# Context loads moved to the sync queue with six buffers, the projection loop unrolled, and expert-weight and fill transfers rescheduled

A Trainium2 kernel in raw Bass, reviewed for correctness before it was run.

## The reference

~~~python
import numpy as np
import jax
import jax.numpy as jnp
def _softmax(x, axis=-1):
    return jax.nn.softmax(x, axis=axis)
def _gelu(x):
    return jax.nn.gelu(x, approximate=True)
def _silu(x):
    return jax.nn.silu(x)
def _sigmoid(x):
    return jax.nn.sigmoid(x)
def _layernorm(x, axis=-1, eps=1e-05):
    m = jnp.mean(x, axis=axis, keepdims=True)
    v = jnp.var(x, axis=axis, keepdims=True)
    return (x - m) / jnp.sqrt(v + eps)
def _scatter_add(tgt, idx, src, axis=0):
    return tgt.at[idx].add(src)
def _segment_sum(src, seg, n):
    return jax.ops.segment_sum(src, seg, n)
kernel_name = 'mk_flamingo_gated_d1_seqx_r8_65349a'
def setup_inputs(seed: int=0):
    np.random.seed(seed)
    _w = jnp.asarray
    def _rec_inputs():
        import jax
        import jax.numpy as jnp
        _rk = jax.random.key(seed)
        x = 7.22e-05 + 1 * jax.random.normal(jax.random.fold_in(_rk, 1), (32, 128, 128), jnp.float32)
        _lenS = 128 - jax.random.randint(jax.random.fold_in(_rk, 7), (32,), 0, max(1, 128 // 4) + 1, jnp.int32)
        _lenS2 = 128 - jax.random.randint(jax.random.fold_in(_rk, 8), (32,), 0, max(1, 128 // 4) + 1, jnp.int32)
        _ctx_1024P = jax.random.normal(jax.random.fold_in(_rk, 11), (32, 16, 128), jnp.float32)
        _ctx_1024c = jax.random.dirichlet(jax.random.fold_in(_rk, 511), 0.3 * jnp.ones((16,), jnp.float32), (32, 128))
        _ctx_1024t = jnp.einsum('bsk,bkd->bsd', _ctx_1024c, _ctx_1024P)
        _ctx_1024t = _ctx_1024t * jax.lax.rsqrt(jnp.mean(jnp.square(_ctx_1024t)) + 1e-12) * 0.953939
        ctx_1024 = 4.13588e-05 + 0.999923 * (_ctx_1024t + 0.3 * jax.random.normal(jax.random.fold_in(_rk, 611), (32, 128, 128), jnp.float32))
        _validS = jnp.arange(128)[None, :] < _lenS[:, None]
        _validS2 = jnp.arange(128)[None, :] < _lenS2[:, None]
        _causal = jnp.tril(jnp.ones((128, 128), dtype=bool))
        mask_BxS2_ff0 = jnp.where(jnp.ones((32, 128), dtype=bool), 0.0, -1000000000.0).astype(jnp.float32)
        _g = jax.random.normal(jax.random.fold_in(_rk, 9001), (2, 1), jnp.float32)
        _g = jnp.sign(_g) * jnp.maximum(jnp.abs(_g), 1.0) + (_g == 0) * 1.0
        g_xattn = _g[0]
        g_ffn = _g[1]
        return (x, ctx_1024, mask_BxS2_ff0, g_xattn, g_ffn)
    x, ctx_1024, mask_BxS2_ff0, g_xattn, g_ffn = _rec_inputs()
    def _L0_xattn_setup():
        import jax, jax.numpy as jnp
        import numpy as np
        B, S, D, H = (4, 256, 128, 16)
        DK = D // H
        WINDOW = 32
        GLOBAL = 16
        NEG_INF = float(np.finfo(np.float32).min)
        def local_window_mask(seq_len, window, global_tokens):
            i = jnp.arange(seq_len)[:, None]
            j = jnp.arange(seq_len)[None, :]
            is_global = (i < global_tokens) | (j < global_tokens)
            out_of_window = jnp.abs(i - j) > window
            return jnp.where(out_of_window & ~is_global, NEG_INF, 0.0).astype(jnp.float32)
        key = jax.random.key(seed)
        ks = jax.random.split(key, 8)
        std = 1.0 / np.sqrt(D)
        return {'q': jax.random.normal(ks[0], (B, S, D), jnp.float32), 'k': jax.random.normal(ks[1], (B, S, D), jnp.float32), 'v': jax.random.normal(ks[2], (B, S, D), jnp.float32), 'attn_mask': jnp.zeros((B, S), jnp.float32), 'wq': jax.random.normal(ks[3], (D, D), jnp.float32) * std, 'bq': jnp.zeros((D,), jnp.float32), 'wk': jax.random.normal(ks[4], (D, D), jnp.float32) * std, 'bk': jnp.zeros((D,), jnp.float32), 'wv': jax.random.normal(ks[5], (D, D), jnp.float32) * std, 'bv': jnp.zeros((D,), jnp.float32), 'wo': jax.random.normal(ks[6], (D, D), jnp.float32) * std, 'bo': jnp.zeros((D,), jnp.float32)}
    _L0_xattn_all = _L0_xattn_setup()
    _L0_xattn_in = {k: v for k, v in _L0_xattn_all.items() if k in ('wq', 'bq', 'wk', 'bk', 'wv', 'bv', 'wo', 'bo')}
    del _L0_xattn_all
    def _L0_ffn_setup():
        import jax, jax.numpy as jnp
        import numpy as np
        TOP_K = 2
        key = jax.random.key(seed)
        ks = jax.random.split(key, 5)
        B, T, D, F, E = (4, 256, 128, 512, 8)
        s = 0.02
        return {'x': jax.random.normal(ks[0], (B, T, D), jnp.float32), 'gate_w': jax.random.normal(ks[1], (D, E), jnp.float32) * s, 'w1': jax.random.normal(ks[2], (E, D, F), jnp.float32) * s, 'w3': jax.random.normal(ks[3], (E, D, F), jnp.float32) * s, 'w2': jax.random.normal(ks[4], (E, F, D), jnp.float32) * s}
    _L0_ffn_all = _L0_ffn_setup()
    _L0_ffn_in = {k: v for k, v in _L0_ffn_all.items() if k in ('gate_w', 'w1', 'w3', 'w2')}
    del _L0_ffn_all
    return {'x': x, 'ctx_1024': ctx_1024, 'mask_BxS2_ff0': mask_BxS2_ff0, 'g_xattn': g_xattn, 'g_ffn': g_ffn, 'L0_xattn_wq': _L0_xattn_in['wq'], 'L0_xattn_bq': _L0_xattn_in['bq'], 'L0_xattn_wk': _L0_xattn_in['wk'], 'L0_xattn_bk': _L0_xattn_in['bk'], 'L0_xattn_wv': _L0_xattn_in['wv'], 'L0_xattn_bv': _L0_xattn_in['bv'], 'L0_xattn_wo': _L0_xattn_in['wo'], 'L0_xattn_bo': _L0_xattn_in['bo'], 'L0_ffn_gate_w': _L0_ffn_in['gate_w'], 'L0_ffn_w1': _L0_ffn_in['w1'], 'L0_ffn_w3': _L0_ffn_in['w3'], 'L0_ffn_w2': _L0_ffn_in['w2']}
def reference(x, ctx_1024, mask_BxS2_ff0, g_xattn, g_ffn, L0_xattn_wq, L0_xattn_bq, L0_xattn_wk, L0_xattn_bk, L0_xattn_wv, L0_xattn_bv, L0_xattn_wo, L0_xattn_bo, L0_ffn_gate_w, L0_ffn_w1, L0_ffn_w3, L0_ffn_w2):
    import jax
    import jax.numpy as jnp
    def _L0_xattn_ref(q, k, v, attn_mask, wq, bq, wk, bk, wv, bv, wo, bo):
        import jax, jax.numpy as jnp
        import numpy as np
        B, S, D, H = (4, 256, 128, 16)
        DK = D // H
        WINDOW = 32
        GLOBAL = 16
        NEG_INF = float(np.finfo(np.float32).min)
        def local_window_mask(seq_len, window, global_tokens):
            i = jnp.arange(seq_len)[:, None]
            j = jnp.arange(seq_len)[None, :]
            is_global = (i < global_tokens) | (j < global_tokens)
            out_of_window = jnp.abs(i - j) > window
            return jnp.where(out_of_window & ~is_global, NEG_INF, 0.0).astype(jnp.float32)
        b, s, d = q.shape
        Q = (q @ wq + bq).reshape(b, s, H, DK).transpose(0, 2, 1, 3)
        K = (k @ wk + bk).reshape(b, s, H, DK).transpose(0, 2, 1, 3)
        V = (v @ wv + bv).reshape(b, s, H, DK).transpose(0, 2, 1, 3)
        scale = 1.0 / np.sqrt(DK)
        scores = jnp.einsum('bhqd,bhkd->bhqk', Q, K) * scale
        scores = scores + attn_mask[:, None, None, :]
        scores = scores + local_window_mask(s, WINDOW, GLOBAL)[None, None, :, :]
        probs = jax.nn.softmax(scores, axis=-1)
        out = jnp.einsum('bhqk,bhkd->bhqd', probs, V)
        out = out.transpose(0, 2, 1, 3).reshape(b, s, d)
        return out @ wo + bo
    def _L0_ffn_ref(x, gate_w, w1, w3, w2):
        import jax, jax.numpy as jnp
        import numpy as np
        TOP_K = 2
        logits = jnp.einsum('btd,de->bte', x, gate_w)
        probs = jax.nn.softmax(logits, axis=-1)
        expert_weights, expert_indices = jax.lax.top_k(probs, TOP_K)
        expert_weights = expert_weights / expert_weights.sum(-1, keepdims=True)
        E = w1.shape[0]
        out = jnp.zeros_like(x)
        for i in range(E):
            wi = jnp.where(expert_indices == i, expert_weights, 0.0).sum(-1)
            h = jax.nn.silu(jnp.einsum('btd,df->btf', x, w1[i])) * jnp.einsum('btd,df->btf', x, w3[i])
            out = out + jnp.einsum('btf,fd->btd', h, w2[i]) * wi[..., None]
        return out
    x = x + jnp.tanh(g_xattn[0]) * _L0_xattn_ref(_layernorm(x, axis=-1), ctx_1024, ctx_1024, mask_BxS2_ff0, L0_xattn_wq, L0_xattn_bq, L0_xattn_wk, L0_xattn_bk, L0_xattn_wv, L0_xattn_bv, L0_xattn_wo, L0_xattn_bo)
    x = x + jnp.tanh(g_ffn[0]) * _L0_ffn_ref(_layernorm(x, axis=-1), L0_ffn_gate_w, L0_ffn_w1, L0_ffn_w3, L0_ffn_w2)
    return x
_drawn_inputs = setup_inputs
def setup_inputs(seed=0):
    import zlib
    import numpy as np
    out = dict(_drawn_inputs(seed))
    spreads = {'L0_xattn_bq': (0.0, 0.42),
     'L0_xattn_bk': (0.0, 0.8),
     'L0_xattn_bv': (0.0, 0.1),
     'L0_xattn_bo': (0.0, 0.1)}
    factors = {'L0_ffn_gate_w': 8.0, 'L0_ffn_w1': 7.887, 'L0_ffn_w3': 7.858, 'L0_ffn_w2': 7.857}
    for name, (base, spread) in spreads.items():
        noise = np.random.default_rng([zlib.crc32(name.encode()), seed]).standard_normal(out[name].shape)
        drawn = base * np.exp(spread * noise) if base else spread * noise
        out[name] = jnp.asarray(drawn.astype(out[name].dtype))
    for name, factor in factors.items():
        out[name] = (out[name] * factor).astype(out[name].dtype)
    return out
~~~

## The kernel before

This version passed the check below.

Parts that the change does not touch are left out, as marked.

~~~python
from contextlib import ExitStack
import numpy as np
import concourse.bass as bass
from concourse import mybir
P = 128
F32 = mybir.dt.float32
BF16 = mybir.dt.bfloat16
I32 = mybir.dt.int32
U32 = mybir.dt.uint32
ALU = mybir.AluOpType
ACT = mybir.ActivationFunctionType
AX = mybir.AxisListType
H = 16
WINDOW, GLOBAL = 32, 16
MASKED = -1e36
EPS = 1e-5
PARTS = 3
def build(nc, x, ctx_in, mask_in, g_xattn, g_ffn, wq, bq, wk, bk, wv, bv, wo, bo, gate_w, w1, w3, w2, out):
    B, S, D = x.shape
    E, _, F = w1.shape
    assert S == P and D == P
    DK = D // H
    T = B * S
    GB = 4
    NG = B // GB
    GT = GB * S
    FC = F // P
    SCALE = float(1.0 / np.sqrt(DK))
    QUART = S // 4
    ROWS_W = QUART + 1
    WIN_AT = (0, 2 * QUART)
    UNIT_AT = tuple(at + ROWS_W + n * DK for at in WIN_AT for n in range(PARTS))
    ROWS_K = WIN_AT[0] + ROWS_W + PARTS * DK
    ROWS_M = WIN_AT[1] + ROWS_W + PARTS * DK
    ROWS_X = ROWS_M + PARTS
    assert WINDOW == QUART and 2 * GLOBAL == QUART and ROWS_K + PARTS <= WIN_AT[1] and ROWS_X <= P
    PRODUCTS = tuple((i, 2 * PARTS - 1 - j) for n in range(PARTS, 0, -1) for i, j in zip(range(n), reversed(range(n))))
    HB = GB
    NB = H // HB
    VW = DK + 1
    NT = 2 * T // P + E - 1
    CAP = T + P
    XW = D + 2
    X_IDX, X_GATE = D, D + 1
    EARLY = NG - 3
    SURE = -((E * (P - 1) - 2 * EARLY * GT) // P)
    RING = 12
    YRING = 4
    mask_d = nc.dram_tensor("mask_parts_scratch", (PARTS, T), BF16, kind="Internal").ap()
    rows_d = nc.dram_tensor("expert_rows_scratch", (E * CAP + E * P, XW), F32, kind="Internal").ap()
    y_d = nc.dram_tensor("choices_scratch", (2 * T + 2 * E * P, D), F32, kind="Internal").ap()
    with ExitStack() as stack:
        def sb(name, shape, dt=F32):
            return stack.enter_context(nc.sbuf_tensor(name, shape, dt))
        def sem(name):
            return stack.enter_context(nc.semaphore(name))
        ps1 = stack.enter_context(nc.psum_tensor("ps_max_scores", [P, 2, 512], F32))
        ps2 = stack.enter_context(nc.psum_tensor("ps_scores", [P, NB, 512], F32))
        psm = stack.enter_context(nc.psum_tensor("ps_values", [P, 512], F32))
        psy = stack.enter_context(nc.psum_tensor("ps_out", [P, 512], F32))
        early = ExitStack()
        def sb_early(name, shape, dt=F32):
            return early.enter_context(nc.sbuf_tensor(name, shape, dt))
# ... lines 64 to 79 left out
        EW = 2 * F + FC * D
# ... lines 81 to 112 left out
        qs = [sb(f"qs{u}", [P, H, GT], BF16) for u in range(2)]
        ks = [sb(f"ks{u}", [P, H, GT], BF16) for u in range(2)]
        pT = sb("pT", [P, H, S])
        npart = sb("npart", [P, P // H, H], BF16)
        oh_sum = sb("oh_sum", [P, E], BF16)
        idx_f = sb("idx_f", [P, 2, GB])
        XCH = 4
        x_loaded = [sem(f"x_loaded{i}") for i in range(XCH)]
        proj_loaded = sem("proj_loaded")
        by_dim_ready = sem("by_dim_ready")
        small_loaded = sem("small_loaded")
        w_loaded = sem("w_loaded")
        ctx_loaded = [sem(f"ctx_loaded{u}") for u in range(2)]
        ident_ready = sem("ident_ready")
        pool_step = sem("pool_step")
        var_ready = sem("var_ready")
        std_ready = sem("std_ready")
        gates_ready = sem("gates_ready")
        xn_written = sem("xn_written")
        xn_turned = sem("xn_turned")
        ctx_turned = sem("ctx_turned")
        turned_copied = sem("turned_copied")
        qk_done = sem("qk_done")
        qk_copied = sem("qk_copied")
        v_done = sem("v_done")
# ... lines 138 to 146 left out
        win_step = sem("win_step")
        win_ready = sem("win_ready")
        fixed_zeroed = sem("fixed_zeroed")
        fixed_loaded = sem("fixed_loaded")
        fixed_ready = sem("fixed_ready")
        rstd_ready = sem("rstd_ready")
        shift_ready = sem("shift_ready")
        WIN_SPANS = 10
        var_stats = sem("var_stats")
        PROJ = 3 + 2
        SMALL = 7
        ctx_v = ctx_in.rearrange("b s d -> s b d")
        STEADY = (NG - 2) // 2
        LOADS = 2 * len(PRODUCTS) + 1
        STAY_ROWS = ((WIN_AT[0], ROWS_W), (ROWS_K, WIN_AT[1] + ROWS_W))
        TILE_COPIES = 2 * len(STAY_ROWS) + 1
        HT = GT // 2
        qk_loaded = [[sem(f"qk_loaded{u}{p}") for p in range(2)] for u in range(2)]
        def load_half(sp, g, p):
            u, at = g % 2, slice(p * HT, (p + 1) * HT)
            for n in range(len(PRODUCTS)):
                for side in range(2):
                    sp.dma_start((qs, ks)[side][u][UNIT_AT[n]:UNIT_AT[n] + DK, :, at],
                                 parts[:, g, PRODUCTS[n][side], at]).then_inc(qk_loaded[u][p], 16)
            sp.dma_start(ks[u][ROWS_K:ROWS_K + PARTS, :, at],
                         mask_d[:, g * GT + p * HT:g * GT + (p + 1) * HT].unsqueeze(1).to_broadcast([PARTS, H, HT]))\
                .then_inc(qk_loaded[u][p], 16)
        def ps_qk(g, u):
            if isinstance(g, int) and g == NG - 1:
                return ps2[:, 0:2]
            return ps2[:, 2:4] if u == 0 else ps1
        def part(g, n):
            return parts[:, g, n:2 * PARTS - n:2 * PARTS - 1 - 2 * n]
        def project_sync(sp):
            x_v = x.rearrange("b s d -> s b d")
            for i in range(XCH):
                n = B // XCH
                sp.dma_start(xs[:, i * n:(i + 1) * n], x_v[:, i * n:(i + 1) * n]).then_inc(x_loaded[i], 16)
                if i == 0:
                    for u in range(2):
                        sp.dma_start(cg[:, u], ctx_v[:, u * GB:(u + 1) * GB]).then_inc(ctx_loaded[u], 16)
                elif i == 1:
                    sp.wait_ge(win_ready, WIN_SPANS + 2)
                    sp.wait_ge(fixed_zeroed, 1)
                    for n in range(2):
                        sp.dma_start(fixed[WIN_AT[n]:WIN_AT[n] + ROWS_W], win[:, n]).then_inc(fixed_loaded, 16)
                    for side, row in enumerate((ROWS_K, ROWS_M)):
                        sp.dma_start(fixed[row:row + PARTS, side], signs[:, side]).then_inc(fixed_loaded, 16)
            for side, (tile, rows) in enumerate(((qs, STAY_ROWS), (ks, STAY_ROWS + ((ROWS_M, ROWS_X),)))):
                sp.wait_ge(fixed_ready, side + 1)
                for lo, hi in rows:
                    sp.dma_start(tile[1][lo:hi], tile[0][lo:hi]).then_inc(tile_copied, 16)
            sp.wait_ge(tile_copied, 16 * TILE_COPIES)
            for g in range(2):
                sp.wait_ge(parts_ready, g + 1)
                sp.wait_ge(mpart_stored, 16)
                for p in range(2):
                    load_half(sp, g, p)
        def window_rows(pool):
            half = QUART - GLOBAL
            spans = ((0, 0, GLOBAL, half, True), (0, 0, 3 * QUART, QUART, False),
                     (1, 0, QUART, QUART, False), (1, 0, 2 * QUART, QUART, True),
                     (0, 1, 2 * QUART, QUART, True), (0, 1, QUART, QUART, False),
                     (1, 1, 3 * QUART, QUART, False), (1, 1, GLOBAL, half, True))
            pool.memset(fixed[:], 0.0).then_inc(fixed_zeroed, 1)
            pool.memset(win[:], 0.0).then_inc(win_step, 1)
            pool.wait_ge(win_step, 1)
            for x, n, col, count, below in spans:
                pool.memset(win[:, n, x, col:col + count], (1.0, MASKED)[x]).then_inc(win_step, 1)
            for col, count in ((GLOBAL, half), (3 * QUART, QUART)):
                pool.memset(win[:, 0, 1, col:col + count], MASKED).then_inc(win_step, 1)
            pool.wait_ge(win_step, 1 + len(spans) + 2)
            for x, n, col, count, below in spans:
                span, place = win[:, n, x, col:col + count], col % QUART
                if below:
                    pool.affine_select(out=span, in_=span, compare_op=ALU.is_ge, fill=0.0, base=-1 - place,
                                       pattern=[[-1, count]], channel_multiplier=1).then_inc(win_ready, 1)
                else:
                    pool.affine_select(out=span, in_=span, compare_op=ALU.is_ge, fill=0.0, base=place,
                                       pattern=[[1, count]], channel_multiplier=-1).then_inc(win_ready, 1)
            span = win[:, 0, 1, GLOBAL:QUART]
            pool.affine_select(out=span, in_=span, compare_op=ALU.is_ge, fill=0.0, base=0,
                               pattern=[[0, half]], channel_multiplier=-1).then_inc(win_ready, 1)
            span = win[:, 0, 1, 3 * QUART:]
            pool.affine_select(out=span, in_=span, compare_op=ALU.is_ge, fill=0.0, base=-QUART,
                               pattern=[[0, QUART]], channel_multiplier=1).then_inc(win_ready, 1)
            for n, value in enumerate((1.0, -1.0)):
                pool.memset(signs[:, n], value).then_inc(win_ready, 1)
        def project_gpsimd(pool):
            pool.memset(ident[:], 0.0).then_inc(pool_step, 1)
            pool.memset(ident_b[:], 0.0).then_inc(pool_step, 1)
            pool.wait_ge(pool_step, 2)
# ... lines 239 to 287 left out
        def project_scalar(act):
            for n, src in (("q", wq), ("k", wk), ("v", wv)):
                act.dma_start(w_sb[n][:], src).then_inc(proj_loaded, 16)
            act.dma_start(bq_col[:], bq.rearrange("(h d a) -> d h a", d=DK, a=1), allow_slow_non_contiguous=True)\
                .then_inc(proj_loaded, 16)
# ... lines 293 to 309 left out
            def copy_turned(g, u):
                act.wait_ge(ctx_turned, g + 1)
                nc.scalar.copy(ctxT[:, u], ps2[:, 1]).then_inc(turned_copied, 1)
                act.wait_ge(xn_turned, g + 1)
                nc.scalar.copy(xnT[:, u], ps2[:, 0]).then_inc(turned_copied, 1)
            def first_part(g, u):
                act.wait_ge(qk_done, g + 1)
                for s, b in enumerate((bqs_col, bk_col)):
                    ins = nc.scalar.activation(parts[:, g, (0, 2 * PARTS - 1)[s]], ps_qk(g, u)[:, s], ACT.Identity,
                                               bias=b[:, 0:1])
                ins.then_inc(qk_copied, 1)
            def normalise(g, u):
                act.wait_ge(shift_ready, g // 2 + 1)
                if g >= 2:
                    act.wait_ge(xn_turned, g - 1)
                for j in range(GB):
                    b = g * GB + j
                    nc.scalar.activation(xn[:, u, j], xs[:, b], ACT.Identity, bias=shift[:, b:b + 1],
                                         scale=rstd[:, b:b + 1]).then_inc(xn_written, 1)
            def load_ctx(g, u):
                act.dma_start(cg[:, u], ctx_v[:, (g + 2) * GB:(g + 3) * GB]).then_inc(ctx_loaded[u], 16)
            normalise(0, 0)
            normalise(1, 1)
            std(1)
            act.wait_ge(gates_ready, 1)
            copy_turned(0, 0)
            load_ctx(0, 0)
            copy_turned(1, 1)
            load_ctx(1, 1)
            normalise(2, 0)
            first_part(0, 0)
            act.wait_ge(mpart_ready, 1)
            act.dma_start(mask_d.rearrange("a (b s) -> b a s", s=S), mpart[:]).then_inc(mpart_stored, 16)
            copy_turned(2, 0)
            std(2)
            load_ctx(2, 0)
            normalise(3, 1)
            first_part(1, 1)
            copy_turned(3, 1)
            std(3)
            load_ctx(3, 1)
            normalise(4, 0)
            first_part(2, 0)
            act.wait_ge(small_loaded, 16 * SMALL)
            nc.scalar.activation(tg[:], gates[:], ACT.Tanh).then_inc(gates_ready, 1)
            for g in range(3, NG - 2):
                copy_turned(g + 1, (g + 1) % 2)
                if g + 3 < NG:
                    load_ctx(g + 1, (g + 1) % 2)
                normalise(g + 2, g % 2)
                first_part(g, g % 2)
            copy_turned(NG - 1, 1)
            return first_part
        def project_vector(dve):
            def statistics(i):
                n = B // XCH
                dve.wait_ge(x_loaded[i], 16)
                for b in range(i * n, (i + 1) * n):
                    nc.vector.bn_stats(stats[:, b], xs[:, b]).then_inc(var_stats, 1)
                dve.wait_ge(var_stats, (2 * i + 1) * n)
                for b in range(i * n, (i + 1) * n):
# ... lines 371 to 374 left out
            def invert(i):
# ... lines 376 to 379 left out
                nc.vector.scalar_tensor_tensor(out=shift[:, i * n:(i + 1) * n], in0=mv[:, i * n:(i + 1) * n, 0],
                                               scalar=-1.0, in1=rstd[:, i * n:(i + 1) * n],
                                               op0=ALU.mult, op1=ALU.mult).then_inc(shift_ready, 1)
            def fix(side):
                to = (qs, ks)[side][0][0:ROWS_X].rearrange("p h (b s) -> p (h b) s", s=S)
                nc.vector.tensor_copy(to, fixed[0:ROWS_X, side].unsqueeze(1).to_broadcast([ROWS_X, H * GB, S]))\
# ... lines 386 to 393 left out
            def split(g, u):
# ... lines 395 to 398 left out
                for s, b in enumerate((bqs_col, bk_col)):
                    ins = nc.vector.scalar_tensor_tensor(
                        out=qkf[:, u, s], in0=ps_qk(g, u)[:, s], scalar=b[:, 0:1],
                        in1=parts[:, g, (0, 2 * PARTS - 1)[s]], op0=ALU.add, op1=ALU.subtract)
                ins.then_inc(split1, 1)
                dve.wait_ge(split1, g * 2 + 1)
                nc.vector.tensor_copy(part(g, 1), qkf[:, u]).then_inc(split1, 1)
# ... lines 406 to 408 left out
            statistics(1)
            dve.wait_ge(fixed_loaded, 16 * 4)
            fix(0)
            invert(1)
            fix(1)
            statistics(2)
            dve.wait_ge(small_loaded, 16 * SMALL)
            for g in range(NG - 2):
                split(g, g % 2)
                bias_v(g)
                if g < 2:
                    invert(g + 2)
                if g == 0:
                    statistics(3)
            return bias_v, split
        def project_tensor(pe):
            def turn(g, u, half):
                if not (isinstance(g, int) and g == 0):
                    pe.wait_ge(turned_copied, g * 2)
                pe.wait_ge(ctx_loaded[u], half * 16 + 16)
                for j in range(GB):
                    ins = nc.tensor.transpose(ps2[:, 1, j * P:(j + 1) * P], cg[:, u, j], ident[:])
                ins.then_inc(ctx_turned, 1)
                pe.wait_ge(xn_written, (g + 1) * GB)
                for j in range(GB):
                    ins = nc.tensor.transpose(ps2[:, 0, j * P:(j + 1) * P], xn[:, u, j], ident[:])
                ins.then_inc(xn_turned, 1)
            def project(g, u):
                pe.wait_ge(turned_copied, g * 2 + 2)
                if not (isinstance(g, int) and (g < 2 or g == NG - 1)):
                    pe.wait_ge(split1, 2 * g - 3)
                bank = ps_qk(g, u)
                nc.tensor.matmul(bank[:, 0], w_by_dim["q"][:], xnT[:, u], start=True, stop=True)
                nc.tensor.matmul(bank[:, 1], w_by_dim["k"][:], ctxT[:, u], start=True, stop=True).then_inc(qk_done, 1)
                if not (isinstance(g, int) and g == 0):
                    pe.wait_ge(v_copied, g)
                for j in range(GB):
                    ins = nc.tensor.matmul(psm[:, j * P:(j + 1) * P], ctxT[:, u, j * P:(j + 1) * P],
                                           w_sb["v"][:], start=True, stop=True)
                ins.then_inc(v_done, 1)
            pe.wait_ge(ident_ready, 2)
            turn(0, 0, 0)
            turn(1, 1, 0)
            pe.wait_ge(proj_loaded, 16 * PROJ)
            pe.wait_ge(by_dim_ready, 2)
            project(0, 0)
            turn(2, 0, 1)
            project(1, 1)
            with pe.Fori(1, STEADY) as it:
                for u in range(2):
                    g = it * 2 + u
                    turn(g + 1, 1 - u, it + u)
                    project(g, u)
            return turn, project
        rmax = sb("rmax", [P, H])
        nmax = sb("nmax", [P, H])
        npT = sb("npT", [PARTS * H, 2, S], BF16)
        vst = sb("vst", [P, 2, H, VW])
        oT = sb("oT", [P, HB * P])
        rden = sb("rden", [P, H])
        attn = sb("attn", [P, H, DK])
        attnT = sb("attnT", [P, S])
        st2 = sb("st2", [P, GB, 6])
        mv2 = sb("mv2", [P, GB, 2])
        rstd2 = sb("rstd2", [P, GB])
        shift2 = sb("shift2", [P, GB])
# ... lines 475 to 530 left out
        AHEAD = 3
        UNROLL = 2 * GB
        LOOPS = B // UNROLL - 2
# ... lines 534 to 537 left out
        QW = P // HB
        ps_on = psm[:].rearrange("p (h v) -> p h v", v=QW)
        class At:
            def __init__(self, it, c):
                self.it, self.c = it, c
                self.b = it * UNROLL + c
# ... lines 544 to 573 left out
        def route(at, phase):
            g = Group(at, 2 if phase == 4 else 1)
            return g if at.j == phase % GB and g.exists() else None
        def stand_alone(eng):
            eng.sem_inc(wait_passed[eng is nc.gpsimd], 1)
        AFTER = At(B // UNROLL - 1, UNROLL)
        LAST = Group(AFTER, 1)
        LATE = 20
        COUNTED = B - 2 * GB + 1
        PLANNING = (COUNTED + 1, COUNTED + 2, COUNTED + 4, COUNTED + 5)
        def attend_sync(sp):
            def load_expert(e):
                sp.dma_start(w_sb_all[:, e, 0:F], w1[e]).then_inc(w_loaded, 16)
                sp.dma_start(w_sb_all[:, e, F:2 * F], w3[e]).then_inc(w_loaded, 16)
                sp.dma_start(w_sb_all[:, e, 2 * F:].rearrange("p (c d) -> p c d", d=D),
                             w2[e].rearrange("(c f) d -> f c d", f=P)).then_inc(w_loaded, 16)
            def expert_when_loaded(g):
                for p in range(2):
                    sp.wait_ge(qk_loaded[g % 2][p], (g // 2 + 1) * (16 * LOADS))
                load_expert(g)
            expert_when_loaded(0)
            expert_when_loaded(1)
            for g in range(2, NG):
                sp.wait_ge(parts_ready, g + 1)
                for p in range(2):
                    sp.wait_ge(scored, ((g - 2) * GB + (p + 1) * (GB // 2)) * NB)
                    load_half(sp, g, p)
                expert_when_loaded(g)
                if g == 3:
                    sp.wait_ge(fill_ready, 1)
                    for e in range(E):
                        sp.dma_start(rows_d[E * CAP + e * P:E * CAP + (e + 1) * P], fill[:, E + e])\
                            .then_inc(fill_stored, 16)
        def attend_tensor(pe, turn_group, project_group):
            def middle(bank):
                return nc.tensor.matmul(bank.rearrange("p (h s) -> p h s", s=S)[:, :, QUART:3 * QUART],
                                        ident_b[:], wmask[:],
                                        start=False, stop=True)
            def score_max(at, banks=range(NB)):
                col = at.j * S
                if at.j % 2 == 0 and 0 in banks:
                    pe.wait_ge(qk_loaded[at.u][at.j // 2], at.turn * (16 * LOADS) + 16 * LOADS)
                for n in banks:
                    if n == 1 and at.is_past(AHEAD):
                        routed(at.plus(-AHEAD))
                    if at.is_past(1) or n >= 2:
# ... lines 620 to 633 left out
            def turn_max(at):
# ... lines 635 to 637 left out
                if at.is_past(4):
                    pe.wait_ge(res_done, at.b - 3)
                nc.tensor.transpose(ps_np, npart[:].rearrange("p a h -> p (a h)"), ident_b[:]).then_inc(npart_turned, 1)
            def score(at):
                col = at.j * S
                pe.wait_ge(nmax_loaded[at.c % 2], at.half * 16 + 16)
                if at.is_past(1):
                    pe.wait_ge(exp_done, at.b * 2)
                for n in range(NB):
# ... lines 647 to 651 left out
                    middle(bank).then_inc(scored, 1)
            def values(at, half):
                if half == 0:
                    pe.wait_ge(vst_ready, at.b + 1)
                    if at.is_past(1):
                        pe.wait_ge(attn_ready, at.b)
                    else:
                        pe.wait_ge(zeroed, 1)
                pe.wait_ge(exp_done, at.b * 2 + (half + 1))
                for n in range(half * (NB // 2), (half + 1) * (NB // 2)):
                    for j in range(HB):
# ... lines 663 to 665 left out
                if half == 1:
                    ins.then_inc(pv_done, 1)
            def turn_values(at):
                pe.wait_ge(oT_ready, at.b + 1)
                for n in range(NB):
                    ins = nc.tensor.transpose(psm[:, n * P:(n + 1) * P], oT[:, n * P:(n + 1) * P], ident[:])
                ins.then_inc(o_turned, 1)
            def turn_attn(at):
                pe.wait_ge(attn_ready, at.b + 1)
                if at.is_past(1):
                    pe.wait_ge(res_done, at.b)
                if at.plus(3).exists():
                    pe.wait_ge(npT_ready, at.b + 4)
                nc.tensor.transpose(ps_aT, attn[:].rearrange("p h d -> p (h d)"), ident[:]).then_inc(attn_turned, 1)
            def project(at):
                pe.wait_ge(attnT_ready, at.b + 1)
                nc.tensor.matmul(ps_y, attnT[:], w_sb["o"][:], start=True, stop=True).then_inc(out_done, 1)
            def turn_rows(r):
                pe.wait_ge(xr_ready, (r.g + 1) * GB)
                for j in range(GB):
                    ins = nc.tensor.transpose(psy[:, j * P:(j + 1) * P], xr[:, r.u, 0, j, 0:D], ident[:])
                ins.then_inc(xr_turned, 1)
            def logits(r):
                pe.wait_ge(xrT_ready, r.g + 1)
                for j in range(GB):
                    ins = nc.tensor.matmul(ps_l[:, j * E:(j + 1) * E], xrT[:, j * P:(j + 1) * P], gate_sb[:],
                                           start=True, stop=True)
                ins.then_inc(logits_done, 1)
            def ranks(r):
                pe.wait_ge(oh_ready, r.g + 1)
# ... lines 696 to 704 left out
            def count(bank, groups):
                pe.wait_ge(oh_summed, groups + 1)
                nc.tensor.matmul(bank[:, 0:E], ones_b[:], oh_sum[:], start=True, stop=True).then_inc(counted, 1)
            def after(part):
                if part == 0:
                    turn_values(AFTER.plus(-1))
# ... lines 711 to 714 left out
                else:
                    project(AFTER.plus(-1))
            def late(t):
                if t == 4:
                    pe.wait_ge(res_done, B)
# ... lines 720 to 750 left out
                if ahead.exists():
                    score_max(ahead, range(2, 3))
                if at.is_past(1) and last.exists():
                    if (r := route(at, 2)):
                        pe.wait_ge(xrT_ready, r.g + 1)
                    turn_attn(last)
                if at.exists():
                    values(at, 1)
                if ahead.exists():
                    score_max(ahead, range(3, 4))
                if at.is_past(1) and last.exists():
                    project(last)
            turn_group(NG - 1, 1, NG // 2 - 1)
            project_group(NG - 2, 0)
            project_group(NG - 1, 1)
            pe.wait_ge(split1, 2 * NG - 5)
            score_max(At(0, 0))
            score_max(At(0, 1))
            turn_max(At(0, 0))
            score_max(At(0, 2))
            turn_max(At(0, 1))
            pe.wait_ge(split1, 2 * NG - 1)
            batches(pe, step)
            return after, late
        def attend_scalar(act, first_part):
            def copy_max(at):
                act.wait_ge(npart_turned, at.b + 1)
                if at.is_past(2):
                    act.wait_ge(nmax_loaded[at.c % 2], at.half * 16)
                nc.scalar.copy(npT[:, at.c % 2], ps_np[0:PARTS * H]).then_inc(npT_ready, 1)
            def load_max(at):
                act.wait_ge(npT_ready, at.b + 1)
                act.dma_start(qs[at.u][ROWS_M:ROWS_X, :, at.j * S:(at.j + 1) * S], npT[:, at.c % 2])\
                    .then_inc(nmax_loaded[at.c % 2], 16)
            def exps(at, n):
# ... lines 786 to 789 left out
                nc.scalar.activation(pT[:, lo * HB:hi * HB].rearrange("p h s -> p (h s)"),
                                     ps2[:, lo:hi].rearrange("p n s -> p (n s)"), ACT.Exp).then_inc(exp_done, 1)
            def copy_values(at):
                act.wait_ge(pv_done, at.b + 1)
                nc.scalar.copy(oT[:], psm[:]).then_inc(oT_ready, 1)
            def copy_attn(at):
                act.wait_ge(attn_turned, at.b + 1)
                nc.scalar.copy(attnT[:], ps_aT).then_inc(attnT_ready, 1)
            def norm_rows(r, half):
                act.wait_ge(r_pool, r.g * 4 + 4)
                for j in range(half * (GB // 2), (half + 1) * (GB // 2)):
# ... lines 801 to 813 left out
            def step(at):
# ... lines 815 to 835 left out
                if (r := route(at, 2)):
                    copy_choice(r)
            def after(part):
                if part == 0:
                    copy_values(AFTER.plus(-1))
                    odds(Group(AFTER, 2))
                else:
                    copy_attn(AFTER.plus(-1))
            def late(t):
                if t in (2, 3):
                    norm_rows(LAST, t - 2)
# ... lines 847 to 858 left out
        def attend_vector(dve, bias_v, split):
# ... lines 860 to 903 left out
            def route_mean(r):
                dve.wait_ge(r_stats, (r.g + 1) * GB)
                stand_alone(dve)
                for j in range(GB):
                    ins = nc.vector.bn_aggr(mv2[:, j], st2[:, j])
                ins.then_inc(r_mean, 1)
            def take_logits(r):
                dve.wait_ge(logits_done, r.g + 1)
# ... lines 912 to 954 left out
            def step(at):
# ... lines 956 to 960 left out
                if at.known and at.b == B - 1:
                    dve.wait_ge(w_loaded, 16 * 3 * E)
                    dve.wait_ge(scored, (B - GB) * NB)
                    for t in range(2):
# ... lines 965 to 983 left out
                if at.known and at.b in PLANNING:
                    plan_sure(dve, PLANNING.index(at.b))
            def after(part):
                if part == 0:
                    normalise(AFTER.plus(-1))
# ... lines 989 to 1184 left out
        def plan_sync(sp):
            sp.wait_ge(end_ready, 1)
            for e in range(E):
                row = sp.value_load(end_i[0:1, e:e + 1], min_val=e * CAP, max_val=e * CAP + T)
                sp.dma_start(rows_d[bass.ds(row, P)], fill[:, e]).then_inc(tail_stored, 16)
            sp.wait_ge(planned, 2)
            sp.wait_ge(tail_stored, 16 * E)
            sp.wait_ge(fill_stored, 16 * E)
            for u in range(2):
                sp.wait_ge(scattered[u], NG // 2 * (2 * GB * 16))
# ... lines 1195 to 1229 left out
        def expert(eng, t):
            return eng.value_load(tile_e[0:1, t:t + 1] if isinstance(t, int) else tile_e[0:1, bass.ds(t, 1)],
                                  min_val=0, max_val=(E - 1) * EW)
        def sent_before(u, turn):
            return turn * (RING // YRING) + u // YRING
        def copy_weights(dve, t, u):
# ... lines 1236 to 1239 left out
        def experts_sync(sp):
            def load(t, u, turn):
                row = sp.value_load(tile_r[0:1, bass.ds(t, 1)], min_val=0, max_val=E * CAP + (E - 1) * P)
                if not (isinstance(t, int) and t < RING):
                    sp.wait_ge(sent[u % YRING], sent_before(u, turn - 1) * 16 + 16)
                sp.dma_start(xg[:, u], rows_d[bass.ds(row, P)]).then_inc(xg_loaded[u], 16)
            sp.wait_ge(planned, 1)
            for u in range(2):
# ... lines 1248 to 1264 left out
        def wait_sent(eng):
            for u in range(YRING):
                eng.wait_ge(sent[u], 16 * len(range(u, NT, YRING)))
        def experts_tensor(pe, after, late):
            def turn_rows(t, u, turn):
                pe.wait_ge(xg_loaded[u], turn * 16 + 16)
                nc.tensor.transpose(ps_x(t), xg[:, u, 0:D], ident[:]).then_inc(xg_turned, 1)
            def up(t, u):
                pe.wait_ge(xgT_ready, t + 1)
                pe.wait_ge(w13_ready, t + 1)
                for n, (bank, done) in enumerate(((ps_a, gate_done), (ps_b, up_done))):
                    for c in range(FC):
                        ins = nc.tensor.matmul(bank[u % 2][:, c * P:(c + 1) * P], w13[:, u % 2, n, c * P:(c + 1) * P],
                                               xgT[:], start=True, stop=True)
                    ins.then_inc(done, 1)
            def down(t, u, at):
                pe.wait_ge(hid_ready, t + 1)
                pe.wait_ge(yt_ready, t + 1)
                for c in range(FC):
                    ins = nc.tensor.matmul(ps_d, hidT[:, u % 2, c * P:(c + 1) * P],
                                           w_sb_all[:].rearrange("p e f -> p (e f)")[:, bass.ds(at + 2 * F + c * D, D)],
                                           start=(c == 0), stop=(c == FC - 1))
                ins.then_inc(down_done, 1)
            def step(t, u, turn):
                before = expert(pe, t - 1)
                up(t, u)
                c = u + 1
                turn_rows(t + 1, c % RING, turn + c // RING)
                down(t - 1, u - 1, before)
            pe.wait_ge(w_loaded, 16 * 3 * E)
            pe.wait_ge(planned, 1)
            pe.wait_ge(exp_done, 2 * B)
# ... lines 1297 to 1313 left out
            down(NT - 1, (NT - 1) % RING, own)
        def experts_scalar(act, after, late):
            def copy_rows(t):
                act.wait_ge(xg_turned, t + 1)
                nc.scalar.copy(xgT[:], ps_x(t)).then_inc(xgT_ready, 1)
            def gate(t, u):
                act.wait_ge(gate_done, t + 1)
                nc.scalar.activation(act_s[:, u % 2], ps_a[u % 2], ACT.Silu).then_inc(silu_done, 1)
            def scale_out(t, u, turn):
                act.wait_ge(down_done, t + 1)
                if not (isinstance(t, int) and t < YRING):
                    act.wait_ge(sent[u % YRING], sent_before(u, turn) * 16)
                nc.scalar.activation(yt[:, u % YRING], ps_d, ACT.Copy, scale=xg[:, u, X_GATE:X_GATE + 1])\
                    .then_inc(yt_ready, 1)
            def step(t, u, turn):
                gate(t, u)
                if not (isinstance(t, int) and t == NT - 1):
# ... lines 1331 to 1345 left out
            scale_out(NT - 1, (NT - 1) % RING, (NT - 1) // RING)
        def experts_vector(dve, after, late):
            def gated(t, u, turn):
                dve.wait_ge(silu_done, t + 1)
                dve.wait_ge(up_done, t + 1)
                nc.vector.tensor_tensor(hidT[:, u % 2], act_s[:, u % 2], ps_b[u % 2],
                                        ALU.mult).then_inc(hid_ready, 1)
            def step(t, u, turn):
                gated(t, u, turn)
                copy_weights(dve, t + 2, u)
# ... lines 1356 to 1366 left out
            for g in range(NG):
# ... lines 1368 to 1372 left out
                nc.vector.tensor_tensor(xs[:, rows], xs[:, rows], y_sb[0][:, rows], ALU.add).then_inc(out_ready, 1)
        def experts_gpsimd(pool, after, late):
            def send(t, u, turn):
                pool.wait_ge(yt_ready, t + 2)
                stand_alone(pool)
# ... lines 1378 to 1383 left out
                late(t)
            tiles(pool, send, LATE, NT)
            wait_sent(pool)
        with nc.Block() as block:
            @block.sync
            def _(sp):
                project_sync(sp)
                attend_sync(sp)
                experts_sync(sp)
            @block.tensor
            def _(pe):
                last_groups = project_tensor(pe)
                after, late = attend_tensor(pe, *last_groups)
                experts_tensor(pe, after, late)
            @block.scalar
            def _(act):
                last_groups = project_scalar(act)
                after, late = attend_scalar(act, last_groups)
                experts_scalar(act, after, late)
            @block.vector
            def _(dve):
                last_groups = project_vector(dve)
                after, late = attend_vector(dve, *last_groups)
                experts_vector(dve, after, late)
            @block.gpsimd
# ... lines 1409 to 1412 left out
_INS = ["x", "ctx_1024", "mask_BxS2_ff0", "g_xattn", "g_ffn", "L0_xattn_wq", "L0_xattn_bq", "L0_xattn_wk",
        "L0_xattn_bk", "L0_xattn_wv", "L0_xattn_bv", "L0_xattn_wo", "L0_xattn_bo", "L0_ffn_gate_w",
        "L0_ffn_w1", "L0_ffn_w3", "L0_ffn_w2"]
def kernel(**inputs):
# ... lines 1417 to 1420 left out
    for name in _INS:
        a = np.ascontiguousarray(inputs[name])
        arrays[f"in_{name}_dram"] = a
        args.append(nc.dram_tensor(f"in_{name}_dram", a.shape, mybir.dt.from_np(a.dtype), kind="ExternalInput").ap())
    shape = inputs["x"].shape
    args.append(nc.dram_tensor("out_0_dram", shape, F32, kind="ExternalOutput").ap())
# ... lines 1427 to 1430 left out
~~~

## The change

The change takes the context loads off the scalar engine's queue and lets the sync engine prefetch them. Six slots are used: two in `cg`, and four in `pT`, which is idle until the first exponentials. The tensor engine's projection loop becomes a static Python loop, so each group can have its own load semaphore. Expert weights are loaded after all query/key transfers with about two transfers outstanding, and the fill-row stores are spread between the later query/key loads.

~~~diff
--- before.py
+++ after.py
@@ -121,9 +121,9 @@
         proj_loaded = sem("proj_loaded")
         by_dim_ready = sem("by_dim_ready")
         small_loaded = sem("small_loaded")
         w_loaded = sem("w_loaded")
-        ctx_loaded = [sem(f"ctx_loaded{u}") for u in range(2)]
+        ctx_loaded = [sem(f"ctx_loaded{g}") for g in range(NG)]
         ident_ready = sem("ident_ready")
         pool_step = sem("pool_step")
         var_ready = sem("var_ready")
         std_ready = sem("std_ready")
@@ -155,9 +155,15 @@
         var_stats = sem("var_stats")
         PROJ = 3 + 2
         SMALL = 7
         ctx_v = ctx_in.rearrange("b s d -> s b d")
-        STEADY = (NG - 2) // 2
+        CTX_SLOTS = 6
+        def ctx_at(g):
+            slot = g % CTX_SLOTS
+            if slot < 2:
+                return cg[:, slot]
+            return pT[:].rearrange("p h s -> p (h s)")[:, (slot - 2) * GT:(slot - 1) * GT]\
+                .rearrange("p (b d) -> p b d", d=D)
         LOADS = 2 * len(PRODUCTS) + 1
         STAY_ROWS = ((WIN_AT[0], ROWS_W), (ROWS_K, WIN_AT[1] + ROWS_W))
         TILE_COPIES = 2 * len(STAY_ROWS) + 1
         HT = GT // 2
@@ -178,21 +184,31 @@
         def part(g, n):
             return parts[:, g, n:2 * PARTS - n:2 * PARTS - 1 - 2 * n]
         def project_sync(sp):
             x_v = x.rearrange("b s d -> s b d")
-            for i in range(XCH):
+            def load_x(i):
                 n = B // XCH
                 sp.dma_start(xs[:, i * n:(i + 1) * n], x_v[:, i * n:(i + 1) * n]).then_inc(x_loaded[i], 16)
-                if i == 0:
-                    for u in range(2):
-                        sp.dma_start(cg[:, u], ctx_v[:, u * GB:(u + 1) * GB]).then_inc(ctx_loaded[u], 16)
-                elif i == 1:
-                    sp.wait_ge(win_ready, WIN_SPANS + 2)
-                    sp.wait_ge(fixed_zeroed, 1)
-                    for n in range(2):
-                        sp.dma_start(fixed[WIN_AT[n]:WIN_AT[n] + ROWS_W], win[:, n]).then_inc(fixed_loaded, 16)
-                    for side, row in enumerate((ROWS_K, ROWS_M)):
-                        sp.dma_start(fixed[row:row + PARTS, side], signs[:, side]).then_inc(fixed_loaded, 16)
+            def load_ctx(g):
+                if g >= CTX_SLOTS:
+                    sp.wait_ge(ctx_turned, g - CTX_SLOTS + 1)
+                sp.dma_start(ctx_at(g), ctx_v[:, g * GB:(g + 1) * GB]).then_inc(ctx_loaded[g], 16)
+            load_x(0)
+            load_ctx(0)
+            load_ctx(1)
+            load_x(1)
+            sp.wait_ge(win_ready, WIN_SPANS + 2)
+            sp.wait_ge(fixed_zeroed, 1)
+            for n in range(2):
+                sp.dma_start(fixed[WIN_AT[n]:WIN_AT[n] + ROWS_W], win[:, n]).then_inc(fixed_loaded, 16)
+            for side, row in enumerate((ROWS_K, ROWS_M)):
+                sp.dma_start(fixed[row:row + PARTS, side], signs[:, side]).then_inc(fixed_loaded, 16)
+            load_ctx(2)
+            load_x(2)
+            load_ctx(3)
+            load_x(3)
+            for g in range(4, NG):
+                load_ctx(g)
             for side, (tile, rows) in enumerate(((qs, STAY_ROWS), (ks, STAY_ROWS + ((ROWS_M, ROWS_X),)))):
                 sp.wait_ge(fixed_ready, side + 1)
                 for lo, hi in rows:
                     sp.dma_start(tile[1][lo:hi], tile[0][lo:hi]).then_inc(tile_copied, 16)
@@ -325,38 +341,30 @@
                 for j in range(GB):
                     b = g * GB + j
                     nc.scalar.activation(xn[:, u, j], xs[:, b], ACT.Identity, bias=shift[:, b:b + 1],
                                          scale=rstd[:, b:b + 1]).then_inc(xn_written, 1)
-            def load_ctx(g, u):
-                act.dma_start(cg[:, u], ctx_v[:, (g + 2) * GB:(g + 3) * GB]).then_inc(ctx_loaded[u], 16)
             normalise(0, 0)
             normalise(1, 1)
             std(1)
             act.wait_ge(gates_ready, 1)
             copy_turned(0, 0)
-            load_ctx(0, 0)
             copy_turned(1, 1)
-            load_ctx(1, 1)
             normalise(2, 0)
             first_part(0, 0)
             act.wait_ge(mpart_ready, 1)
             act.dma_start(mask_d.rearrange("a (b s) -> b a s", s=S), mpart[:]).then_inc(mpart_stored, 16)
             copy_turned(2, 0)
             std(2)
-            load_ctx(2, 0)
             normalise(3, 1)
             first_part(1, 1)
             copy_turned(3, 1)
             std(3)
-            load_ctx(3, 1)
             normalise(4, 0)
             first_part(2, 0)
             act.wait_ge(small_loaded, 16 * SMALL)
             nc.scalar.activation(tg[:], gates[:], ACT.Tanh).then_inc(gates_ready, 1)
             for g in range(3, NG - 2):
                 copy_turned(g + 1, (g + 1) % 2)
-                if g + 3 < NG:
-                    load_ctx(g + 1, (g + 1) % 2)
                 normalise(g + 2, g % 2)
                 first_part(g, g % 2)
             copy_turned(NG - 1, 1)
             return first_part
@@ -421,14 +429,14 @@
                 if g == 0:
                     statistics(3)
             return bias_v, split
         def project_tensor(pe):
-            def turn(g, u, half):
+            def turn(g, u):
                 if not (isinstance(g, int) and g == 0):
                     pe.wait_ge(turned_copied, g * 2)
-                pe.wait_ge(ctx_loaded[u], half * 16 + 16)
+                pe.wait_ge(ctx_loaded[g], 16)
                 for j in range(GB):
-                    ins = nc.tensor.transpose(ps2[:, 1, j * P:(j + 1) * P], cg[:, u, j], ident[:])
+                    ins = nc.tensor.transpose(ps2[:, 1, j * P:(j + 1) * P], ctx_at(g)[:, j], ident[:])
                 ins.then_inc(ctx_turned, 1)
                 pe.wait_ge(xn_written, (g + 1) * GB)
                 for j in range(GB):
                     ins = nc.tensor.transpose(ps2[:, 0, j * P:(j + 1) * P], xn[:, u, j], ident[:])
@@ -446,21 +454,16 @@
                     ins = nc.tensor.matmul(psm[:, j * P:(j + 1) * P], ctxT[:, u, j * P:(j + 1) * P],
                                            w_sb["v"][:], start=True, stop=True)
                 ins.then_inc(v_done, 1)
             pe.wait_ge(ident_ready, 2)
-            turn(0, 0, 0)
-            turn(1, 1, 0)
+            turn(0, 0)
+            turn(1, 1)
             pe.wait_ge(proj_loaded, 16 * PROJ)
             pe.wait_ge(by_dim_ready, 2)
-            project(0, 0)
-            turn(2, 0, 1)
-            project(1, 1)
-            with pe.Fori(1, STEADY) as it:
-                for u in range(2):
-                    g = it * 2 + u
-                    turn(g + 1, 1 - u, it + u)
-                    project(g, u)
-            return turn, project
+            for g in range(NG - 2):
+                project(g, g % 2)
+                turn(g + 2, g % 2)
+            return project
         rmax = sb("rmax", [P, H])
         nmax = sb("nmax", [P, H])
         npT = sb("npT", [PARTS * H, 2, S], BF16)
         vst = sb("vst", [P, 2, H, VW])
@@ -582,30 +585,31 @@
         COUNTED = B - 2 * GB + 1
         PLANNING = (COUNTED + 1, COUNTED + 2, COUNTED + 4, COUNTED + 5)
         def attend_sync(sp):
             def load_expert(e):
-                sp.dma_start(w_sb_all[:, e, 0:F], w1[e]).then_inc(w_loaded, 16)
-                sp.dma_start(w_sb_all[:, e, F:2 * F], w3[e]).then_inc(w_loaded, 16)
-                sp.dma_start(w_sb_all[:, e, 2 * F:].rearrange("p (c d) -> p c d", d=D),
-                             w2[e].rearrange("(c f) d -> f c d", f=P)).then_inc(w_loaded, 16)
-            def expert_when_loaded(g):
-                for p in range(2):
-                    sp.wait_ge(qk_loaded[g % 2][p], (g // 2 + 1) * (16 * LOADS))
-                load_expert(g)
-            expert_when_loaded(0)
-            expert_when_loaded(1)
+                for n, (to, src) in enumerate((
+                        (w_sb_all[:, e, 0:F], w1[e]), (w_sb_all[:, e, F:2 * F], w3[e]),
+                        (w_sb_all[:, e, 2 * F:].rearrange("p (c d) -> p c d", d=D),
+                         w2[e].rearrange("(c f) d -> f c d", f=P)))):
+                    if 3 * e + n >= 2:
+                        sp.wait_ge(w_loaded, 16 * (3 * e + n - 1))
+                    sp.dma_start(to, src).then_inc(w_loaded, 16)
+            def store_fill(e):
+                if e == 0:
+                    sp.wait_ge(fill_ready, 1)
+                sp.dma_start(rows_d[E * CAP + e * P:E * CAP + (e + 1) * P], fill[:, E + e]).then_inc(fill_stored, 16)
             for g in range(2, NG):
                 sp.wait_ge(parts_ready, g + 1)
                 for p in range(2):
                     sp.wait_ge(scored, ((g - 2) * GB + (p + 1) * (GB // 2)) * NB)
                     load_half(sp, g, p)
-                expert_when_loaded(g)
-                if g == 3:
-                    sp.wait_ge(fill_ready, 1)
-                    for e in range(E):
-                        sp.dma_start(rows_d[E * CAP + e * P:E * CAP + (e + 1) * P], fill[:, E + e])\
-                            .then_inc(fill_stored, 16)
-        def attend_tensor(pe, turn_group, project_group):
+                    if g >= 4:
+                        store_fill((g - 4) * 2 + p)
+            for g in range(NG):
+                for p in range(2):
+                    sp.wait_ge(qk_loaded[g % 2][p], (g // 2 + 1) * (16 * LOADS))
+                load_expert(g)
+        def attend_tensor(pe, project_group):
             def middle(bank):
                 return nc.tensor.matmul(bank.rearrange("p (h s) -> p h s", s=S)[:, :, QUART:3 * QUART],
                                         ident_b[:], wmask[:],
                                         start=False, stop=True)
@@ -759,9 +763,8 @@
                 if ahead.exists():
                     score_max(ahead, range(3, 4))
                 if at.is_past(1) and last.exists():
                     project(last)
-            turn_group(NG - 1, 1, NG // 2 - 1)
             project_group(NG - 2, 0)
             project_group(NG - 1, 1)
             pe.wait_ge(split1, 2 * NG - 5)
             score_max(At(0, 0))
@@ -1392,9 +1395,9 @@
                 experts_sync(sp)
             @block.tensor
             def _(pe):
                 last_groups = project_tensor(pe)
-                after, late = attend_tensor(pe, *last_groups)
+                after, late = attend_tensor(pe, last_groups)
                 experts_tensor(pe, after, late)
             @block.scalar
             def _(act):
                 last_groups = project_scalar(act)
~~~

## The check

The check is the build for the chip, then a run in the instruction-level simulator with its race detector on. The run must end, and the outputs must be finite and agree with the reference within bounds. The ways it can end:

A. it passes
B. a data race: two accesses to the same memory (SBUF, PSUM or DRAM) that nothing orders, a PSUM bank conflict among them
C. a semaphore race: a wait that different increments can meet, or an increment or clear that is not ordered with a wait and can change what the wait sees
D. deadlock or hang: instructions wait on each other for ever, whether the build finds the cycle, the simulator stops, or the run times out
E. NaN or inf turns up in an output or on the way
F. wrong values: finite, but they differ from the reference by more than the check allows
G. a read of memory that was never written or still holds another tile's data, or an access out of bounds
H. the build refuses the kernel: no space, an operand or instruction that the hardware rules do not allow, or a check of the builder such as low-precision accumulation
I. the chip stops the program with an error

## The review, before the run

**Context slots.** `ctx_at` maps groups 0 and 1 to `cg`, groups 2 to 5 to the four 512-float quarters of `pT` (16×128 = 2048), and groups 6 and 7 back to `cg`. `load_ctx(6)` waits `ctx_turned` ≥ 1 and `load_ctx(7)` waits ≥ 2. Both increments come from the last transpose that reads the slot. Each `ctx_loaded[g]` receives one DMA, and PE waits 16 on it. Shapes `[P, GB, D]` and fp32 match. Safe.

**`pT` handed to attention.** Its visible later writer is `ACT.Exp`. ACT has already waited `ctx_turned` ≥ g+1 for every group in `copy_turned`, so the overwrite follows the transposes. Safe.

**PE order.** The old order was turn 0, turn 1, project 0, turn 2, project 1, then turn(g+1), project(g) for g = 2..5, then turn 7, project 6, project 7. The new loop, `project(g)` then `turn(g + 2)` for g = 0..5, emits the same sequence. Parities and the thresholds on `turned_copied`, `split1` and `v_copied` are unchanged. PSUM bank use is unchanged.

**Deadlock.** SP now needs `ctx_turned` ≥ 2 before it issues the tile copies. Turn 1 needs `turned_copied` ≥ 2. That needs x chunks 0 and 1, the statistics, `gates_ready` and contexts 0 and 1. The visible loads are all issued earlier on SP, and no visible part of that chain waits on `tile_copied` or `parts_ready`. The fixed-row DMAs also precede the new waits. No cycle found.

**Query/key reuse.** The old code had SP wait on `qk_loaded` between turns; that wait moves to the end. `load_half(g)` still waits `scored` for group g−2. PE reached that score only after `qk_loaded` ≥ turn·208+208 (LOADS = 13, 16·13 = 208). Turns on one semaphore therefore stay ordered through PE. The trailing SP waits of 208, 416 and 624 are already guaranteed when reached, and 832 is the full total.

**Fill stores.** For g = 4..7 and p = 0, 1, `(g - 4) * 2 + p` covers 0..7 once. The total `16 * E` that `plan_sync` awaits is preserved.

**Expert loads.** This is the least trusted place. All 24 DMAs increment the one semaphore `w_loaded`, and each from index k = 2 is now preceded by `sp.wait_ge(w_loaded, 16 * (3 * e + n - 1))`, that is 16·(k−1).

At k = 2, DMAs 0 and 1 have both been issued and nothing has waited for either. The threshold is 16, while 32 increments may arrive. DMA 0 alone can meet it, DMA 1 alone can meet it, or eight increments from each can. The same ambiguity recurs at later k: k DMAs are issued and the wait asks for one DMA's worth less than the total.

The Trainium skill, page "DMA: Bandwidth & Descriptors", says that completion is not FIFO per issuing engine, and that two in-flight DMAs sharing a semaphore can jointly satisfy an intermediate threshold. Sharing the SP queue does not resolve this.

No data depends on the intermediate waits. The weights' visible readers, in `attend_vector` and `experts_tensor`, wait for the whole `16 * 3 * E`, and each load has its own destination. Values should stay right and the throttle cannot hang, since the first k DMAs eventually deliver 16·k. The exposure is to a detector that judges the semaphore itself.

Visible DMA waits elsewhere use a complete total (`fixed_loaded`, `tile_copied`, `fill_stored`) or a semaphore per slot or group (`x_loaded`, `ctx_loaded`, `sent`, `xg_loaded`). The old `w_loaded` was only awaited at its full total in the visible code. This throttle breaks that pattern. Alternating two semaphores, or waiting for all issued loads, would make it determinate.

**Numerics, space.** The arithmetic is unchanged and no tensor is added. Six more semaphores are allocated, and the visible declarations give no sign of running out.

Chances: A 36%, B 4%, C 50%, D 4%, E 1%, F 1%, G 1%, H 2%, I 1%.

Forecast: C

## The result

The version failed with a semaphore race.

~~~text
SemaphoreRace: SP (I-324) waits for semaphore $107 w_loaded >= 16, which can be met by SP (I-321) (incremented it to 16) and also by SP (I-322) (incremented it to 32): on hardware the wait may pass after either.
~~~

## The repair

A later version passed the same check. Against the failing version:

~~~diff
--- before.py
+++ after.py
@@ -115,19 +115,19 @@
         pT = sb("pT", [P, H, S])
         npart = sb("npart", [P, P // H, H], BF16)
         oh_sum = sb("oh_sum", [P, E], BF16)
         idx_f = sb("idx_f", [P, 2, GB])
         XCH = 4
         x_loaded = [sem(f"x_loaded{i}") for i in range(XCH)]
         proj_loaded = sem("proj_loaded")
         by_dim_ready = sem("by_dim_ready")
         small_loaded = sem("small_loaded")
-        w_loaded = sem("w_loaded")
+        w_loaded = [sem(f"w_loaded{u}") for u in range(2)]
         ctx_loaded = [sem(f"ctx_loaded{g}") for g in range(NG)]
         ident_ready = sem("ident_ready")
         pool_step = sem("pool_step")
         var_ready = sem("var_ready")
         std_ready = sem("std_ready")
         gates_ready = sem("gates_ready")
         xn_written = sem("xn_written")
         xn_turned = sem("xn_turned")
         ctx_turned = sem("ctx_turned")
@@ -584,21 +584,22 @@
         LATE = 20
         COUNTED = B - 2 * GB + 1
         PLANNING = (COUNTED + 1, COUNTED + 2, COUNTED + 4, COUNTED + 5)
         def attend_sync(sp):
             def load_expert(e):
                 for n, (to, src) in enumerate((
                         (w_sb_all[:, e, 0:F], w1[e]), (w_sb_all[:, e, F:2 * F], w3[e]),
                         (w_sb_all[:, e, 2 * F:].rearrange("p (c d) -> p c d", d=D),
                          w2[e].rearrange("(c f) d -> f c d", f=P)))):
-                    if 3 * e + n >= 2:
-                        sp.wait_ge(w_loaded, 16 * (3 * e + n - 1))
-                    sp.dma_start(to, src).then_inc(w_loaded, 16)
+                    count = 3 * e + n
+                    if count >= 2:
+                        sp.wait_ge(w_loaded[count % 2], 16 * (count // 2))
+                    sp.dma_start(to, src).then_inc(w_loaded[count % 2], 16)
             def store_fill(e):
                 if e == 0:
                     sp.wait_ge(fill_ready, 1)
                 sp.dma_start(rows_d[E * CAP + e * P:E * CAP + (e + 1) * P], fill[:, E + e]).then_inc(fill_stored, 16)
             for g in range(2, NG):
                 sp.wait_ge(parts_ready, g + 1)
                 for p in range(2):
                     sp.wait_ge(scored, ((g - 2) * GB + (p + 1) * (GB // 2)) * NB)
                     load_half(sp, g, p)
@@ -956,19 +957,20 @@
                     nc.vector.scalar_tensor_tensor(out=xr[:, r.u, 1, :, X_GATE], in0=ed1[:], scalar=tg[:, 1:2],
                                                    in1=ed[:], op0=ALU.mult, op1=ALU.mult).then_inc(gates_written, 1)
             def step(at):
                 last, ahead = at.plus(-1), at.plus(AHEAD)
                 out = last if at.is_past(1) and last.exists() else None
                 chosen, placed = route(last, 2), route(at, 4)
                 if out:
                     normalise(out)
                 if at.known and at.b == B - 1:
-                    dve.wait_ge(w_loaded, 16 * 3 * E)
+                    for loaded in w_loaded:
+                        dve.wait_ge(loaded, 16 * 3 * E // 2)
                     dve.wait_ge(scored, (B - GB) * NB)
                     for t in range(2):
                         copy_weights(dve, t, t)
                 if chosen:
                     take_logits(chosen)
                 if placed:
                     take_ranks(placed)
                 if at.known and at.b == COUNTED:
                     dve.wait_ge(counted, 1)
@@ -1288,19 +1290,20 @@
                                            w_sb_all[:].rearrange("p e f -> p (e f)")[:, bass.ds(at + 2 * F + c * D, D)],
                                            start=(c == 0), stop=(c == FC - 1))
                 ins.then_inc(down_done, 1)
             def step(t, u, turn):
                 before = expert(pe, t - 1)
                 up(t, u)
                 c = u + 1
                 turn_rows(t + 1, c % RING, turn + c // RING)
                 down(t - 1, u - 1, before)
-            pe.wait_ge(w_loaded, 16 * 3 * E)
+            for loaded in w_loaded:
+                pe.wait_ge(loaded, 16 * 3 * E // 2)
             pe.wait_ge(planned, 1)
             pe.wait_ge(exp_done, 2 * B)
             turn_rows(0, 0, 0)
             up(0, 0)
             after(0)
             turn_rows(1, 1, 0)
             after(1)
             up(1, 1)
             after(2)
~~~

## Why

The fault is the throttle added to `load_expert`. Both of these lines use one semaphore for all 24 weight transfers (E = 8, three each):

`sp.wait_ge(w_loaded, 16 * (3 * e + n - 1))`
`sp.dma_start(to, src).then_inc(w_loaded, 16)`

Write k for `3 * e + n`. Transfers k = 0 and k = 1 are issued without a wait on `w_loaded`. Before k = 2 the sync engine waits for 16·(2−1) = 16. By then two transfers have been issued, worth 32 increments, and nothing has established that either finished. Either one alone takes the count to 16.

The tool says this: `SP (I-324)` waits for `w_loaded >= 16`, which `SP (I-321)` (to 16) or `SP (I-322)` (to 32) can meet. Only the wait at k = 2 has threshold 16, and only transfers k = 0 and k = 1 precede it, so those are the two increments named. What lies at number 323 is not shown.

The line means "transfer k−2 has landed", but it tests a sum. The Trainium skill, page "DMA: Bandwidth & Descriptors", states that completions are not first-in-first-out per issuing engine and that two transfers in flight on one semaphore can jointly fill an intermediate count. Issuing both from the sync queue therefore does not make the sum mean the older one.

The same arithmetic leaves every later threshold one transfer short of what has been issued. The report names only the first, so the later ones are an inference, not run.

A threshold below the final total is not by itself the fault. The trailing `qk_loaded` waits for 208, 416 and 624 are below 832. They are unchanged in the version that passed; by the visible code, the matrix engine's `qk_loaded` waits and the `scored` waits had already established those counts.

The repair splits `w_loaded` by `count % 2` and waits for `16 * (count // 2)` on the semaphore of the same parity. Before count = 2, only transfer 0 has incremented `w_loaded[0]`, and the wait is for its full 16. Before count = 3, only transfer 1 has incremented `w_loaded[1]`. Before count = 4, transfers 0 and 2 are on `w_loaded[0]`, and the wait is for 32, all they will give. Each wait asks for everything issued so far on its semaphore, so only one set of increments can meet it. At most one earlier weight transfer, of the other parity, can still be in flight when the next is issued. This is a cure: the wait now means that the transfer two places back, and all before it of that parity, have landed.

The two consumer edits, in `attend_vector` and `experts_tensor`, follow from the split. Each semaphore receives 12 × 16 = 192, which is `16 * 3 * E // 2`.

The context slots in `pT`, the per-group `ctx_loaded`, the unrolled projection loop, the interleaved `store_fill` and the order of the loads are untouched by the repair. They had nothing to do with this failure.

No run shows what the failing version's outputs would have been.

## On a chip

The wait may also pass early on a chip, since the page "DMA: Bandwidth & Descriptors" says an intermediate count does not tell which bytes have landed. By the visible code the harm is a looser limit on transfers in flight and not wrong data: each load has its own destination, and the visible readers wait for the full 16·24 = 384. This rests on that page and the visible code; no chip run is shown.

## The review in hindsight

The review named both the fault and the letter. The deciding step was to put the threshold beside what had been issued: "At k = 2, DMAs 0 and 1 have both been issued and nothing has waited for either. The threshold is 16, while 32 increments may arrive." The tool reports that same pair and that same threshold.

It then kept two questions apart. It found that no visible reader depends on the intermediate counts, and did not take that as proof that the semaphore is sound. It also cleared the trailing `qk_loaded` waits by finding what had already established their counts, rather than by comparing thresholds with totals.

Of its two suggested remedies, alternating two semaphores is the repair that passed. The other, "waiting for all issued loads", would also be determinate by the same reasoning, but from k = 2 on it would leave only one weight transfer in flight at a time, which the review did not say; that variant is not run.

## What to carry to other kernels

When a change adds a throttle on transfers, compare each wait with everything issued on that semaphore by then, and with the count that earlier waits have already established. If the threshold is above the established count but below the issued total, and more than one transfer is still open, different transfers can meet it, even when all come from one queue. For a depth of two, alternate two semaphores and wait for everything issued so far on the one about to be used; then divide the consumers' final totals to match.
